# A change to a kernel

A Trainium2 kernel in raw Bass. Each change is traced through the code before it is run; then its result is given, and at the end why.

## The inputs

The reference program's inputs, by name, type and shape:

~~~text
dense_ctx: float32 [2048, 16]
ids: int32 [2048, 39]
tbl_0: float32 [1000, 16]
tbl_1: float32 [125000, 16]
tbl_2: float32 [1250, 16]
tbl_3: float32 [12500, 16]
tbl_4: float32 [125000, 16]
tbl_5: float32 [1000, 16]
tbl_6: float32 [1000, 16]
tbl_7: float32 [125000, 16]
tbl_8: float32 [1250, 16]
tbl_9: float32 [1250, 16]
tbl_10: float32 [125000, 16]
tbl_11: float32 [125000, 16]
tbl_12: float32 [1000, 16]
tbl_13: float32 [12500, 16]
tbl_14: float32 [1250, 16]
tbl_15: float32 [12500, 16]
tbl_16: float32 [1000, 16]
tbl_17: float32 [1000, 16]
tbl_18: float32 [125000, 16]
tbl_19: float32 [1000, 16]
tbl_20: float32 [125000, 16]
tbl_21: float32 [1250, 16]
tbl_22: float32 [12500, 16]
tbl_23: float32 [1250, 16]
tbl_24: float32 [125000, 16]
tbl_25: float32 [1000, 16]
tbl_26: float32 [12500, 16]
tbl_27: float32 [12500, 16]
tbl_28: float32 [1000, 16]
tbl_29: float32 [12500, 16]
tbl_30: float32 [12500, 16]
tbl_31: float32 [1000, 16]
tbl_32: float32 [125000, 16]
tbl_33: float32 [125000, 16]
tbl_34: float32 [1000, 16]
tbl_35: float32 [12500, 16]
tbl_36: float32 [12500, 16]
tbl_37: float32 [12500, 16]
tbl_38: float32 [1000, 16]
W_top1: float32 [272, 512]
b_top1: float32 [512]
W_top2: float32 [512, 256]
b_top2: float32 [256]
W_top3: float32 [256, 1]
L0_rec_w0: float32 [39, 39, 128]
L0_rec_w1: float32 [39, 64, 128]
L0_rec_w2: float32 [39, 64, 128]
L0_rec_b0: float32 [128]
L0_rec_b1: float32 [128]
L0_rec_b2: float32 [128]
~~~

## The kernel

This version passes the check below. Parts that the changes do not touch are left out, as marked.

~~~python
import numpy as np
import concourse.bass as bass
from concourse import mybir
from concourse.alu_op_type import AluOpType as ALU
from contextlib import ExitStack
BATCH, FIELDS, DIM = 2048, 39, 16
MAPS = 128
HALF = MAPS // 2
ROWS = 128
GROUPS = BATCH // ROWS
CHAN = DIM // 2
COLS = ROWS * CHAN
BANK = 512
CHUNKS = 2 * GROUPS
SHIFTS = FIELDS // 2 + 1
PER0 = 3
N0 = -(-SHIFTS // PER0)
N1 = -(-FIELDS // 2)
TILES = N1 + N0 + N1
TRIPLE = FIELDS * PER0
PERIODS = 2
FLAT = FIELDS * DIM
TURNED = -(-FLAT // 128)
PIECE = 2
PIECES = N1 // PIECE
RING0 = 4
D1, D2, D3, DENSE = 272, 512, 256, 16
CTX = 64 + DENSE
PAIRED = range(0, N1)
SQUARED = range(N1, N1 + N0)
LAST = range(N1 + N0, TILES)
PLAN = "PFPFPFPFDPFDPFDPFDVV" "FFFFFFF" "PFPFPFPFDPFDPFDPFDFV"
SPLIT, ON_DVE = "VDP", "VD"
NP, NH = 8, 5
LATE = 2
LZ = 4
SUB, SUB_D = 3, 2
KEEP_AT = 30
SUM01_AT, SUM2_AT = N1 + LZ + 2, N1 + 1
TURN_AT, COPY_AT, WRITE_AT, GATHER_AT = 13, 15, 16, 20
EARLY_BLOCKS = 3
BLOCKS = [range(FIELDS)[128 // DIM * q:128 // DIM * (q + 1)] for q in range(TURNED)]
STAGE_AT = 13
OFFSET, AFTER = 3, 12
TOP_TILES, FEATS_TILES = 8, 12
CAST_AT, TURN_TOP_AT = 41, 42
def layer_of(j):
    return 1 if j in PAIRED else 0 if j in SQUARED else 2
def rows_of(j):
    if j in SQUARED:
        u = j - N1
        return FIELDS * min(PER0, SHIFTS - PER0 * u)
    t = j if j in PAIRED else j - N1 - N0
    return HALF * min(2, FIELDS - 2 * t)
def stacked(j):
    return PLAN[j] == "V" and rows_of(j) == HALF
def rank(j, kinds):
    return sum(PLAN[i] in kinds for i in range(j))
def slot(j, kinds, ring):
    short = -rank(TILES, kinds) % ring
    whole = rank(TILES, kinds) - short * (ring - 1)
    assert whole >= 0
    r = rank(j, kinds)
    return r % ring if r < whole else (r - whole) % (ring - 1)
def pairs():
    firsts, taken = [], set()
    for j in [*PAIRED[:-2], *LAST[:-2]]:
        if j not in taken and "D" not in PLAN[j:j + 2] and slot(j + 1, PLAN, NP) == slot(j, PLAN, NP) + 1:
            firsts.append(j)
            taken |= {j, j + 1}
    return firsts
def earlier(j, kinds, ring):
    for back, upto in ((0, j), (1, TILES)):
        for i in reversed(range(upto)):
            if PLAN[i] in kinds and slot(i, kinds, ring) == slot(j, kinds, ring):
                return back, i
def gather_slots():
    free = [p for p in range(GATHER_AT + 1, 2 * TILES) if PLAN[p % TILES] != "P"]
    among = [p for p in free if p % TILES in SQUARED]
    rest = [p for p in free if p % TILES not in SQUARED]
    need = FIELDS - len(among)
    return sorted(among + [rest[i * len(rest) // need] for i in range(need)])
GATHERS = gather_slots()
DOUBLED = pairs()
FIRST_D = [next((j for j in of if PLAN[j] == "D"), None) for of in (PAIRED, LAST)]
assert all(PLAN[j] != "D" or j + SUB_D <= of[-1] for of in (PAIRED, LAST) for j in of)
class Turn:
    def __init__(self, loop, plus):
        self.loop, self.plus = loop, plus
        self.fixed, self.odd = loop is None, plus % 2
    def shift(self, n):
        return Turn(self.loop, self.plus + n)
    def number(self):
        return self.plus
    def real(self):
        return not self.fixed or 0 <= self.plus < CHUNKS
    def count(self, per, plus):
        return self.linear(2 * per, per * self.plus + plus)
    def group(self, per, plus):
        return self.linear(per, per * (self.plus // 2) + plus)
    def linear(self, per, plus):
        return plus if self.fixed else self.loop * per + plus
def turns(engine, emit, loops=GROUPS - 1):
    for j in range(TILES):
        emit(Turn(None, -1), j)
    for p in range(2 * TILES + OFFSET):
        emit(Turn(None, p // TILES), p % TILES)
    with engine.Fori(1, loops) as g:
        for p in range(OFFSET, OFFSET + 2 * TILES):
            emit(Turn(g, p // TILES), p % TILES)
    for p in range(2 * loops * TILES + OFFSET, CHUNKS * TILES + AFTER):
        emit(Turn(None, p // TILES), p % TILES)
def build(nc, a, out):
    f32, f32r, i32 = mybir.dt.float32, mybir.dt.float32r, mybir.dt.int32
    ACT, AX = mybir.ActivationFunctionType, mybir.AxisListType
    ALL = "FVDP"
    plan_f = PLAN.count("F")
    plan_r = TILES - plan_f
    x_periods = nc.dram_tensor("x_periods", (GROUPS, PERIODS, FLAT, ROWS), f32, kind="Internal").ap()
    kept = nc.dram_tensor("features", (GROUPS, 128, 2 * ROWS), f32, kind="Internal").ap()
    ctx = ExitStack()
    with ctx:
        def sb(name, shape, dt=f32):
            return ctx.enter_context(nc.sbuf_tensor(name, shape, dt))
        def ps(name, banks):
            return ctx.enter_context(nc.psum_tensor(name, [128, banks * BANK], f32))
        def sem(name):
            return ctx.enter_context(nc.semaphore(name))
        with nc.sbuf_tensor("spread_r", [128, N1, COLS], f32r) as spread_r:
# ... lines 130 to 148 left out
        with nc.sbuf_tensor("low", [128, NP, COLS], f32r) as low:
            pass
        prod = sb("prod", [128, NP, COLS])
        high = sb("high", [128, NH, COLS], f32r)
        zacc = [ps("zacc_a", 2), ps("zacc_b", 2)]
        maps1, maps2 = ps("maps1", 2), ps("maps2", 2)
# ... lines 155 to 174 left out
        s_thrice = sem("s_thrice")
        s_shifted = [sem(f"s_shifted{u}") for u in range(N0)]
        s_spread = [sem(f"s_spread{q}") for q in range(PIECES)]
        s_prod = sem("s_prod")
        s_square = sem("s_square")
        s_round = sem("s_round")
        s_lowv = sem("s_lowv")
        s_lowp = sem("s_lowp")
        s_mm = sem("s_mm")
# ... lines 184 to 206 left out
        s_out = sem("s_out")
        def n_kind(turn, j, kinds):
            at_start = sum(PLAN[i] in kinds for i in SQUARED)
            if turn.fixed and turn.number() < 0:
                return rank(j, kinds) - rank(N1, kinds)
            if turn.fixed and turn.number() == CHUNKS - 1 and j in LAST:
                return turn.count(rank(TILES, kinds), rank(j, kinds))
            return turn.count(rank(TILES, kinds), at_start + rank(j, kinds))
        def low_done(turn, j):
            if PLAN[j] == "P":
                return s_lowp, n_kind(turn, j, "P") + 1
            return s_lowv, n_kind(turn, j, ON_DVE) + 1
        def made(turn, j):
            if PLAN[j] == "D":
                return zacc[(turn.odd + 1) % 2]
            return prod[:, slot(j, ALL, NP), :]
        def n_tile(turn, j, plus=0):
            if turn.fixed and turn.number() < 0:
                return j - N1 + plus
            missing = N0 - LATE if turn.fixed and turn.number() == CHUNKS - 1 and j in LAST else 0
            return turn.count(TILES, N0 + LATE + j - missing + plus)
        def n_late(turn, j):
            return n_tile(turn, j, LATE)
        def tail(of):
            split = [j for j in of if PLAN[j] in SPLIT]
            return split[-1] if split and split[-1] + LATE >= of[-1] else None
        def n_whole(turn, of):
            end = tail(of)
            extra = 1 + (0 if end is None else end + LATE - of[-1])
            return n_tile(turn, of[-1], extra)
        def step_back(turn, j, n):
            for _ in range(n):
                j -= 1
                if j < 0:
                    turn, j = turn.shift(-1), TILES - 1
                    if turn.fixed and turn.number() < 0:
                        return None
                if not has(turn, j):
                    return None
            return turn, j
        def n_prod(turn, j):
            return turn.count(2 * N1, j if j in PAIRED else j - N0)
        def n_square(turn, j):
            return turn.shift(1).count(N0, j - N1)
        def has(turn, j):
            if j in SQUARED:
                return turn.shift(1).real()
            return turn.real()
        def before(turn, j, kinds, ring):
            back, i = earlier(j, kinds, ring)
            then = turn.shift(-back) if back else turn
            if then.fixed and not has(then, i):
                return before(then, i, kinds, ring) if then.number() >= 0 or i in LAST else None
            return then, i
        staged = spread[:, :, :].rearrange("p t c -> p (t c)")
        def stage(first, n):
            at_ = STAGE_AT * COLS + first * MAPS
            assert at_ + n * MAPS <= N1 * COLS
            return staged[:, at_:at_ + n * MAPS].rearrange("p (t s) -> p t s", s=MAPS)
        st0a, st0b = stage(0, N0), stage(N0, N0)
        st1, st2 = stage(2 * N0, N1), stage(2 * N0 + N1, N1)
        at = [0]
        staged_r = spread_r[:, :, :].rearrange("p t c -> p (t c)")
        def mlp(parts, n):
            at[0] += n
            assert at[0] <= N1 * COLS
            return staged[0:parts, at[0] - n:at[0]], staged_r[0:parts, at[0] - n:at[0]]
        def cut(views, shape):
            return [v.rearrange("p (t n) -> p t n", t=shape) for v in views]
# ... lines 276 to 293 left out
        def mlp_bank(k):
            return zacc[k % 4 // 2][:, k % 2 * BANK:(k % 2 + 1) * BANK]
        w0, w1, w2 = a["L0_rec_w0"], a["L0_rec_w1"], a["L0_rec_w2"]
        PER = BANK // ROWS
        FULL = N1 - 1
        block = ctx.enter_context(nc.Block())
        def staged_tile(j):
            rows = rows_of(j)
            return (st1[0:rows, j, :] if j in PAIRED else st0a[0:rows, j - N1, :] if j in SQUARED
                    else st2[0:rows, j - N1 - N0, :])
        later_split = [j for j in [*PAIRED, *LAST] if PLAN[j] != "F"][24:]
        early_tiles = [j for j in [*PAIRED, *LAST] if j not in later_split]
        late_tiles = [*SQUARED, *later_split]
        def weight_home(j):
            tiles = early_tiles if j in early_tiles else late_tiles
            r = [i for i in tiles if PLAN[i] != "F"].index(j)
            return [*zacc, maps1][r // 8][:, r % 8 * MAPS:(r % 8 + 1) * MAPS]
        def first_bank(q):
            return q % 2 * BANK
        def w0_run(start, n):
            return w0.rearrange("h k s -> (h k) s")[start:start + (n - 1) * (FIELDS + 1) + 1:FIELDS + 1, :]
        @block.sync
        def _(sp):
# ... lines 317 to 327 left out
            def load_w0(runs):
                for u, s, lo, hi in runs:
                    f, g = (lo - s) % FIELDS, (lo + PER0 * u) % FIELDS
                    sp.dma_start(st0a[s * FIELDS + lo:s * FIELDS + hi, u, :], w0_run(f * FIELDS + g, hi - lo)
                                 ).then_inc(s_wload, 16)
            whole = (TURNED - 1) * 128
            def group_of(n):
                return n.group(1, 0)
            def write_x(n):
                sp.wait_ge(s_x, n.group(1, 1))
                for k in range(PERIODS):
                    to = x_periods[bass.ds(group_of(n), 1), k, :, :]
                    sp.dma_start(to[:, 0:whole, :].rearrange("g (q p) b -> (g p) q b", p=128), x[:, 0:TURNED - 1, :]
                                 ).then_inc(s_written, 16)
                    sp.dma_start(to[:, whole:FLAT, :].rearrange("g p b -> (g p) b"), x[0:FLAT - whole, TURNED - 1, :]
                                 ).then_inc(s_written, 16)
            def period(n, first, rows):
                flat = x_periods[bass.ds(group_of(n), 1), :, :, :].rearrange("g k (f d) b -> (g k f) (d b)", d=DIM)
                return flat[first:first + rows, n.odd * COLS:(n.odd + 1) * COLS]
            def load_shifted(n, u):
                for s in range(rows_of(N1 + u) // FIELDS):
                    sp.dma_start(shifted[s * FIELDS:(s + 1) * FIELDS, u % RING0, :], period(n, PER0 * u, FIELDS)
                                 ).then_inc(s_shifted[u], 16)
            def load_first(n):
                if n.fixed and n.number() < 2:
                    sp.wait_ge(s_first_w, 16 * PERIODS * TURNED)
                else:
                    sp.wait_ge(s_written, n.group(32 * PERIODS, 0))
                for s in range(PER0):
                    sp.dma_start(x_thrice[s * FIELDS:(s + 1) * FIELDS, :], period(n, FIELDS - s, FIELDS)
                                 ).then_inc(s_thrice, 16)
                for u in range(RING0):
                    load_shifted(n, u)
            def load_spread(n, q):
                for h in range(2):
                    first = h * FIELDS + 2 * PIECE * q + h
                    tiles = len(range(2 * PIECE * q + h, min(FIELDS, 2 * PIECE * (q + 1)), 2))
                    src = period(n, first, 2 * tiles - 1)[0:2 * tiles - 1:2, :]
                    sp.dma_start(spread[h * HALF:(h + 1) * HALF, PIECE * q:PIECE * q + tiles, :],
                                 src.unsqueeze(0).to_broadcast([HALF, tiles, COLS])).then_inc(s_spread[q], 16)
            def write_block(q):
                rows = min(128, FLAT - 128 * q)
                if q < TURNED - 1:
                    sp.wait_ge(s_first_x, q + 1)
                else:
                    sp.wait_ge(s_x, 1)
                for k in range(PERIODS):
                    sp.dma_start(x_periods[0, k, 128 * q:128 * q + rows, :], x[0:rows, q, :]).then_inc(s_first_w, 16)
            third = -(-len(W0_RUNS) // EARLY_BLOCKS)
            for q in range(TURNED):
                load_w0(W0_RUNS[third * q:third * (q + 1)])
                write_block(q)
                if q < EARLY_BLOCKS:
                    sp.wait_ge(s_first_w, 16 * PERIODS * (q + 1))
                    for piece in (2 * q, 2 * q + 1):
                        load_spread(Turn(None, 0), piece)
            def load_top():
                wt1, wt2 = a["W_top1"], a["W_top2"]
                loads = [
                    (m_w1[0:HALF, 0, :], wt1[HALF:2 * HALF, :]), (m_w1[HALF:128, 0, :], wt1[0:HALF, :]),
                    (m_w1[:, 1, :], wt1[MAPS:2 * MAPS, :]), (m_w1d, wt1[2 * MAPS:D1, :]),
                    (m_ident, a["ident"]),
                    (m_dense, a["dense_ctx"].rearrange("(g p) e -> p g e", p=128)),
                    (m_w2, wt2.rearrange("(t p) n -> p t n", p=128)),
                    (m_w3, a["W_top3"].rearrange("(t p) o -> p (t o)", p=128)),
                    (m_b1, a["b_top1"].rearrange("(t p) -> p t", p=128)),
                    (m_b2, a["b_top2"].rearrange("(t p) -> p t", p=128)),
                ]
                assert len(loads) == MLP_LOADS
                for dst, src in loads:
                    sp.dma_start(dst, src, allow_slow_non_contiguous=True).then_inc(s_mlp, 16)
            def load_features(n):
                sp.wait_ge(s_kept, 16 * PER * (n + 1))
                sp.dma_start(m_feats[:, PER * n:PER * (n + 1), :, :].rearrange("p g w b -> p g (w b)"),
                             kept[PER * n:PER * (n + 1), :, :].rearrange("g p c -> p g c")).then_inc(s_feats[n], 16)
            def emit(turn, j):
                nxt, after = turn.shift(1), turn.shift(2)
                if turn.fixed and turn.number() == -1 and j == 0:
                    load_first(nxt)
                if j == WRITE_AT and not turn.odd and after.real():
                    write_x(after)
                u = j - N1 - 1 + RING0
                if RING0 <= u < N0 and nxt.real():
                    sp.wait_ge(s_square, nxt.count(N0, u - RING0 + 1))
                    load_shifted(nxt, u)
                if turn.fixed and turn.number() == -1 and j == SQUARED[-1]:
                    sp.wait_ge(s_prep, 1)
                    for q in range(2 * EARLY_BLOCKS, PIECES):
                        load_spread(nxt, q)
                if j == SQUARED[-1] and after.real():
                    sp.wait_ge(s_square, nxt.count(N0, N0))
                    load_first(after)
                if turn.fixed and turn.number() == CHUNKS - 1:
                    if j == LAST[TOP_TILES - 1] + 1:
                        sp.wait_ge(s_prod, n_prod(turn, LAST[TOP_TILES - 1]) + 1)
                        load_top()
                    if j == LAST[FEATS_TILES - 1] + 1:
                        sp.wait_ge(s_prod, n_prod(turn, LAST[FEATS_TILES - 1]) + 1)
                        for n in range(3):
                            load_features(n)
                q = (j - LAST[0]) // PIECE
                if j in LAST and (j - LAST[0]) % PIECE == PIECE - 1 and turn.real() and nxt.real():
                    sp.wait_ge(s_prod, n_prod(turn, j) + 1)
                    load_spread(nxt, q)
            turns(sp, emit, GROUPS - 2)
            sp.wait_ge(s_feat, 2 * GROUPS)
            sp.dma_start(kept[GROUPS - 1, :, :], feat[:, :, :].rearrange("p w b -> p (w b)")).then_inc(s_kept, 16)
            load_features(3)
            sp.wait_ge(s_hc, 28)
            sp.dma_start(out.rearrange("b o -> o b"), m_y[0:1, :]).then_inc(s_out, 16)
            sp.wait_ge(s_out, 16)
        @block.gpsimd
        def _(pool):
            tables = [a[f"tbl_{f}"] for f in range(FIELDS)]
            nc.gpsimd.memset(mark[:, :], 0.0).then_inc(s_mark, 1)
            def gather(first, last, of=None):
                for f in range(first, last):
                    nc.gpsimd.indirect_dma_start(
                        out=landed[:, f, :], out_offset=None, in_=tables[f],
                        in_offset=bass.IndirectOffsetOnAxis(ap=rows_id[:, f:f + 1], axis=0),
                    ).then_inc(of or s_gather, 16)
            def touch():
                nc.gpsimd.tensor_tensor(mark[:, 0:1], mark[:, 0:1], mark[:, 1:2], ALU.add).then_inc(s_mark, 1)
            def numbers(n, group):
                pool.wait_ge(s_turned, n.group(1, 0))
                pool.wait_ge(s_mark, n.group(2, -1))
                touch()
                nc.gpsimd.tensor_copy(rows_id[:, :], all_ids[:, bass.ds(group, 1), :].rearrange("p g f -> p (g f)")
                                      ).then_inc(s_ids, 1)
                pool.wait_ge(s_ids, n.group(1, 0))
                pool.wait_ge(s_mark, n.group(2, 0))
                touch()
            def low_part(turn, j):
                rows, at_ = rows_of(j), slot(j, ALL, NP)
                pool.wait_ge(s_round, n_kind(turn, j, SPLIT) + 1)
                nc.gpsimd.tensor_tensor(low[0:rows, at_, :], prod[0:rows, at_, :], high[0:rows, slot(j, SPLIT, NH), :],
                                        ALU.subtract).then_inc(s_lowp, 1)
            def emit(turn, j):
                if turn.fixed and turn.number() == -1 and j == 0:
                    pool.wait_ge(s_first, 16)
                    for q, fields in enumerate(BLOCKS):
                        gather(fields[0], fields[-1] + 1, s_first_g[q])
                    pool.wait_ge(s_all, 16)
                    numbers(turn.shift(3), 1)
                    gather(0, 12)
                if PLAN[j] == "P" and has(turn, j):
                    low_part(turn, j)
                if turn.fixed and turn.number() == -1 and j in SQUARED:
                    gather(12 + 2 * (j - N1), 14 + 2 * (j - N1))
                if turn.fixed and turn.number() == 0 and j < 13:
                    gather(26 + j, 27 + j)
                if turn.fixed and turn.number() == CHUNKS - 1 and j == LAST[TOP_TILES - 1] + 1:
                    pool.wait_ge(s_prod, n_prod(turn, LAST[TOP_TILES - 1]) + 1)
                    nc.gpsimd.memset(m_wc.bitcast(f32), 0.0)
                    nc.gpsimd.memset(m_ctx.bitcast(f32), 0.0).then_inc(s_gaps, 1)
                fetched = turn.shift(3 if turn.odd else 4)
                if fetched.real() and (not turn.fixed or turn.number() >= 0):
                    if j == GATHER_AT and not turn.odd:
                        numbers(fetched, fetched.group(1, 0))
                    if turn.odd * TILES + j in GATHERS:
# ... lines 488 to 495 left out
        def _(act):
            act.wait_ge(s_zero, 1)
            def load_w0(runs):
                for u, s, lo, hi in runs:
                    if (u, s) != (0, 0):
                        f, g = (lo - s) % FIELDS, (lo + PER0 * u) % FIELDS
                        act.dma_start(st0b[s * FIELDS + lo:s * FIELDS + hi, u, :], w0_run(g * FIELDS + f, hi - lo)
                                      ).then_inc(s_wload, 16)
            def copy_block(q):
                rows = min(128, FLAT - 128 * q)
                if q < TURNED - 1:
                    act.wait_ge(s_first_t, q + 1)
                else:
                    act.wait_ge(s_turned, 1)
                nc.scalar.activation(x[0:rows, q, :], maps2[0:rows, first_bank(q):first_bank(q) + ROWS], ACT.Copy
                                     ).then_inc(s_first_x if q < TURNED - 1 else s_x, 1)
# ... lines 512 to 515 left out
            def cast_weights(tiles):
                for j in tiles:
                    rows = rows_of(j)
                    if PLAN[j] == "F":
                        last = nc.scalar.activation(w_plain[0:rows, rank(j, "F"), :], staged_tile(j), ACT.Copy)
                        continue
                    nc.scalar.activation(weight_home(j)[0:rows, :], staged_tile(j), ACT.Copy)
                    if stacked(j):
                        nc.scalar.activation(w_high[HALF:128, rank(j, SPLIT), :], staged_tile(j), ACT.Copy)
                    last = nc.scalar.activation(w_high[0:rows, rank(j, SPLIT), :], staged_tile(j), ACT.Copy)
                last.then_inc(s_cast, 1)
            act.wait_ge(s_wload12, 16 * 4)
            cast_weights([j for j in early_tiles if j in PAIRED])
# ... lines 529 to 535 left out
            def take(turn, layer):
                z = zacc[(turn.odd + {1: 0, 0: 1, 2: 0}[layer]) % 2]
                b = bias[:, layer:layer + 1]
                if layer == 2:
                    act.wait_ge(s_mm, n_whole(turn, LAST))
                    if not turn.fixed or turn.number() > 0:
                        act.wait_ge(s_sum2, turn.count(1, 0))
                    nc.scalar.activation(direct2[:, :], z[:, :], ACT.Relu, bias=b).then_inc(s_z2, 1)
                    return
                if layer == 0:
                    act.wait_ge(s_mm, n_whole(turn, SQUARED))
                    if turn.real():
                        act.wait_ge(s_prod, turn.count(2 * N1, N1))
                        act.wait_ge(s_sum01, turn.count(1, 1))
                    to, keep, s = maps1, HALF, s_z0
                else:
                    act.wait_ge(s_mm, n_whole(turn, PAIRED))
                    if not turn.fixed or turn.number() > 0:
                        act.wait_ge(s_prod, turn.count(2 * N1, 0))
                        act.wait_ge(s_sum01, turn.count(1, 0))
                    to, keep, s = maps2, 0, s_z1
                nc.scalar.activation(to[0:HALF, :], z[0:HALF, :], ACT.Relu, bias=b[0:HALF, :])
                nc.scalar.activation(to[HALF:128, :], z[0:HALF, :], ACT.Relu, bias=b[0:HALF, :])
                nc.scalar.activation(direct01[keep:keep + HALF, :], z[HALF:128, :], ACT.Relu,
                                     bias=b[HALF:128, :]).then_inc(s, 1)
            def copy_x(n):
                act.wait_ge(s_turned, n.group(1, 1))
                if n.fixed and n.number() < 4:
                    act.wait_ge(s_first_w, 16 * PERIODS * TURNED)
                else:
                    act.wait_ge(s_written, n.group(32 * PERIODS, -32 * PERIODS))
                whole = (TURNED - 1) * ROWS
                nc.scalar.activation(x[:, 0:TURNED - 1, :].rearrange("p q b -> p (q b)"), maps2[:, 0:whole], ACT.Copy)
                nc.scalar.activation(x[0:FLAT - whole, TURNED - 1, :], maps2[0:FLAT - whole, whole:whole + ROWS], ACT.Copy
                                     ).then_inc(s_x, 1)
            def cast_top():
                act.wait_ge(s_mlp, 16 * MLP_LOADS)
                act.wait_ge(s_gaps, 1)
                nc.scalar.activation(m_w1h, m_w1, ACT.Copy).then_inc(s_cast_top, 1)
                for at_ in (0, 64):
                    last = nc.scalar.activation(m_wc[at_:at_ + DENSE, :], m_w1d, ACT.Copy)
                last.then_inc(s_wc, 1)
                nc.scalar.activation(m_w2h, m_w2, ACT.Copy).then_inc(s_cast_top, 1)
            def copy_dense(i):
                act.wait_ge(s_dense, i + 1)
                for at_ in (0, 32):
                    last = nc.scalar.activation(m_ctx[at_:at_ + DENSE, i * COLS:(i + 1) * COLS],
                                                sides[i][0:DENSE, :], ACT.Copy)
                last.then_inc(s_dense_c, 1)
            def high_features(n):
                act.wait_ge(s_feats[n], 16)
                nc.scalar.activation(m_fh[:, PER * n:PER * (n + 1), :, :], m_feats[:, PER * n:PER * (n + 1), :, :],
                                     ACT.Copy).then_inc(s_fh, 1)
            def emit(turn, j):
                nxt, last = turn.shift(1), turn.shift(-1)
                if turn.fixed and turn.number() == -1 and j == 0:
                    act.wait_ge(s_const, 16 * 4)
                if PLAN[j] in SPLIT and has(turn, j):
                    h, rows = slot(j, SPLIT, NH), rows_of(j)
                    if j in SQUARED:
                        act.wait_ge(s_square, n_square(turn, j) + 1)
                    else:
                        act.wait_ge(s_prod, n_prod(turn, j) + 1)
                    was = before(turn, j, SPLIT, NH)
                    if was:
                        act.wait_ge(*low_done(*was))
                        act.wait_ge(s_mm, (n_late if stacked(was[1]) else n_tile)(*was) + 1)
                    nc.scalar.activation(high[0:rows, h, :], made(turn, j)[0:rows, :], ACT.Copy
                                         ).then_inc(s_round, 1)
                if j == COPY_AT and not turn.odd and turn.shift(2).real():
                    copy_x(turn.shift(2))
                if nxt.real() and j == N1 + N0 - 1 + LZ:
                    take(turn, 0)
                if j == N1 - 1 + LZ and turn.real():
                    take(turn, 1)
                if turn.fixed and turn.number() == CHUNKS - 1 and j == CAST_AT:
                    cast_top()
                if turn.fixed and turn.number() == CHUNKS and j == 0:
                    high_features(0)
                    copy_dense(0)
                if j == LZ - 1 and last.real():
                    take(last, 2)
                if j == KEEP_AT and not turn.odd and turn.shift(-2).real():
                    done = turn.shift(-2)
                    act.wait_ge(s_feat, done.group(2, 2))
                    act.dma_start(kept[bass.ds(done.group(1, 0), 1), :, :].rearrange("g p c -> p (g c)"),
                                  feat[:, :, :].rearrange("p w b -> p (w b)")).then_inc(s_kept, 16)
            turns(act, emit)
            copy_dense(1)
            for k, (layer, n, m) in enumerate(MLP_STEPS):
                act.wait_ge(s_h, k + 1)
                bank = mlp_bank(k)
                if layer == 1:
                    i = n % 2 * 4 + m
                    nc.scalar.activation(m_h1[:, i, :], bank, ACT.Relu, bias=m_b1[:, m:m + 1]).then_inc(s_hc, 1)
                    act.wait_ge(s_hc, k + 1)
                    nc.scalar.activation(m_h1h[:, i, :], m_h1[:, i, :], ACT.Copy).then_inc(s_h1h, 1)
                    if m == 0 and n < 3:
                        high_features(n + 1)
                elif layer == 2:
                    nc.scalar.activation(m_h2[:, n % 2 * 2 + m, :], bank, ACT.Relu, bias=m_b2[:, m:m + 1]
                                         ).then_inc(s_hc, 1)
                else:
                    nc.scalar.activation(m_y[0:1, n * BANK:(n + 1) * BANK], bank[0:1, :], ACT.Copy
                                         ).then_inc(s_hc, 1)
        @block.vector
        def _(dve):
            nc.vector.memset(st0b[:, 0, :], 0.0).then_inc(s_zero, 1)
            for j in (PAIRED[-1], LAST[-1]):
                if stacked(j):
                    nc.vector.memset(w_low[HALF:128, rank(j, SPLIT), :].bitcast(f32), 0.0)
            nc.vector.memset(sums[:, :, :, :], 0.0)
            def split_weights(tiles):
                for j in tiles:
                    if PLAN[j] != "F":
                        rows = rows_of(j)
                        nc.vector.tensor_tensor(w_low[0:rows, rank(j, SPLIT), :], weight_home(j)[0:rows, :],
                                                w_high[0:rows, rank(j, SPLIT), :], ALU.subtract)
            dve.wait_ge(s_wload, 16 * N_WLOADS)
            nc.vector.tensor_tensor(st0a[0:TRIPLE, 0:N0 - 1, :], st0a[0:TRIPLE, 0:N0 - 1, :], st0b[0:TRIPLE, 0:N0 - 1, :],
                                    ALU.add)
            fewer = rows_of(N1 + N0 - 1)
            nc.vector.tensor_tensor(st0a[0:fewer, N0 - 1, :], st0a[0:fewer, N0 - 1, :], st0b[0:fewer, N0 - 1, :],
                                    ALU.add).then_inc(s_fold, 1)
            dve.wait_ge(s_cast, 2)
            split_weights(early_tiles)
            nc.vector.memset(mark_dve[:, 0:1], 0.0).then_inc(s_fold, 1)
            dve.wait_ge(s_cast, 3)
            split_weights(late_tiles)
            nc.vector.memset(mark_dve[:, 1:2], 0.0).then_inc(s_prep, 1)
            def low_part(turn, j):
                rows = rows_of(j)
                whole, top = made(turn, j)[0:rows, :], high[0:rows, slot(j, SPLIT, NH), :]
                dve.wait_ge(s_round, n_kind(turn, j, SPLIT) + 1)
                to = high[HALF:128, slot(j, SPLIT, NH), :] if stacked(j) else low[0:rows, slot(j, ALL, NP), :]
                nc.vector.tensor_tensor(to, whole, top, ALU.subtract).then_inc(s_lowv, 1)
            def product(turn, j):
                if j - 1 in DOUBLED:
                    return
                rows, count = rows_of(j), 2 if j in DOUBLED else 1
                to = made(turn, j)[0:rows, :]
                held = [was for was in (before(turn, i, ALL, NP) for i in range(j, j + count)) if was]
                for was in held:
                    if stacked(was[1]):
                        dve.wait_ge(*low_done(*was))
                held = [was for was in held if not stacked(was[1])]
                if held:
                    late = {was: 0 if PLAN[was[1]] == "F" else LATE for was in held}
                    was = max(held, key=lambda w: w[0].plus * TILES + w[1] + late[w])
                    dve.wait_ge(s_mm, n_tile(*was, late[was]) + 1)
                if j == FIRST_D[0] and (not turn.fixed or turn.number() > 0):
                    dve.wait_ge(s_z2, turn.count(1, 0))
                if j == FIRST_D[1] and turn.shift(1).real():
                    dve.wait_ge(s_z0, turn.count(1, 2))
                if PLAN[j] == "D" and j not in FIRST_D:
                    dve.wait_ge(s_lowv, n_kind(turn, j, ON_DVE))
                if j in SQUARED:
                    u, nxt = j - N1, turn.shift(1)
                    if u == 0:
                        dve.wait_ge(s_thrice, nxt.count(16 * PER0, 16 * PER0))
                    blocks = rows // FIELDS
                    dve.wait_ge(s_shifted[u], nxt.count(16 * blocks, 16 * blocks))
                    nc.vector.tensor_tensor(to, shifted[0:rows, u % RING0, :], x_thrice[0:rows, :],
                                            ALU.mult).then_inc(s_square, 1)
                    return
                t = j if j in PAIRED else j - N1 - N0
                if j in PAIRED:
                    if t == 0:
                        dve.wait_ge(s_z0, turn.count(1, 1))
                    for i in range(t, t + count):
                        if i % PIECE == 0:
                            dve.wait_ge(s_spread[i // PIECE], turn.count(32, 32))
                elif t == 0:
                    dve.wait_ge(s_z1, turn.count(1, 1))
                maps = maps1 if j in PAIRED else maps2
                if count == 2:
                    at_ = slot(j, ALL, NP)
                    nc.vector.tensor_tensor(prod[:, at_:at_ + 2, :], spread[:, t:t + 2, :],
                                            maps[:, :].unsqueeze(1).to_broadcast([128, 2, COLS]), ALU.mult
                                            ).then_inc(s_prod, 2)
                    return
                nc.vector.tensor_tensor(to, spread[0:rows, t, :], maps[0:rows, :], ALU.mult).then_inc(s_prod, 1)
            def channel_sum(turn, which, step):
                src, ready, done = ((direct01, s_z1, s_sum01), (direct2, s_z2, s_sum2))[which]
                if step == 0:
                    dve.wait_ge(ready, turn.count(1, 1))
                    nc.vector.tensor_tensor(src[:, 0:COLS // 2], src[:, 0:COLS // 2], src[:, COLS // 2:COLS], ALU.add
                                            ).then_inc(s_half, 1)
                elif step == 1:
                    dve.wait_ge(s_half, turn.count(4, 2 * which + 1))
                    nc.vector.tensor_tensor(src[:, 0:2 * ROWS], src[:, 0:2 * ROWS], src[:, 2 * ROWS:4 * ROWS],
                                            ALU.add).then_inc(s_half, 1)
                else:
                    dve.wait_ge(s_half, turn.count(4, 2 * which + 2))
                    if not turn.odd and (not turn.fixed or turn.number() > 0):
                        dve.wait_ge(s_feat, turn.count(1, 0))
                    nc.vector.tensor_tensor(sums[:, which, turn.odd, :], src[:, 0:ROWS], src[:, ROWS:2 * ROWS],
                                            ALU.add).then_inc(done, 1)
            def feature(turn, which):
                dve.wait_ge((s_sum01, s_sum2)[which], turn.count(1, 1))
                if which == 0 and (not turn.fixed or turn.number() > 1):
                    dve.wait_ge(s_kept, turn.group(16, 0))
                nc.vector.tensor_tensor(feat[:, which, :],
                                        sums[:, which, 0, :], sums[:, which, 1, :], ALU.add).then_inc(s_feat, 1)
            def emit(turn, j):
                nxt, last = turn.shift(1), turn.shift(-1)
                if has(turn, j):
                    product(turn, j)
                for kind, behind in (("D", SUB_D), ("V", SUB)):
                    then, i = (turn, j - behind) if j >= behind else (last, j - behind + TILES)
                    if PLAN[i] == kind and has(then, i):
                        low_part(then, i)
                if turn.real() and 0 <= j - SUM01_AT < 3:
                    channel_sum(turn, 0, j - SUM01_AT)
                if turn.real() and turn.odd and j == SUM01_AT + 3:
                    feature(turn, 0)
                if turn.fixed and turn.number() == CHUNKS and j == SUB:
                    split_top()
                sum2_at = LZ + 2 if turn.fixed and turn.number() == CHUNKS else SUM2_AT
                if last.real() and 0 <= j - sum2_at < 3:
                    channel_sum(last, 1, j - sum2_at)
                if last.real() and last.odd and j == sum2_at + 3:
                    feature(last, 1)
            def low_dense(i):
                dve.wait_ge(s_dense_c, i + 1)
                cols = slice(i * COLS, (i + 1) * COLS)
                nc.vector.tensor_tensor(m_ctx[64:CTX, cols], sides[i][0:DENSE, :], m_ctx[0:DENSE, cols],
                                        ALU.subtract).then_inc(s_ctx, 1)
            def low_features(n):
                dve.wait_ge(s_fh, n + 1)
                part = slice(PER * n, PER * (n + 1))
                nc.vector.tensor_tensor(m_fl[:, part, :, :], m_feats[:, part, :, :], m_fh[:, part, :, :],
                                        ALU.subtract).then_inc(s_fl, 1)
            def split_top():
                dve.wait_ge(s_wc, 1)
                nc.vector.tensor_tensor(m_wc[32:32 + DENSE, :], m_w1d, m_wc[0:DENSE, :], ALU.subtract)
                low_features(0)
                low_dense(0)
            turns(dve, emit)
            low_dense(1)
            for n in range(4):
                for m in range(4):
                    dve.wait_ge(s_h1h, 4 * n + m + 1)
                    i = n % 2 * 4 + m
                    nc.vector.tensor_tensor(m_h1l[:, i, :], m_h1[:, i, :], m_h1h[:, i, :], ALU.subtract
                                            ).then_inc(s_h1l, 1)
                    if m == 0 and n < 3:
                        low_features(n + 1)
        @block.tensor
        def _(pe):
            def contract(turn, j):
                layer = layer_of(j)
                z = zacc[(turn.odd + {1: 0, 0: 1, 2: 0}[layer]) % 2]
                rows = rows_of(j)
                of = {1: PAIRED, 0: SQUARED, 2: LAST}[layer]
                first, last = j == of[0], j == of[-1] and tail(of) is None
                if first and layer == 1:
                    pe.wait_ge(s_z0, turn.count(1, 1))
                    if not turn.fixed or turn.number() > 0:
                        pe.wait_ge(s_z1, turn.count(1, 0))
                if first and layer == 0 and turn.real():
                    if not turn.fixed or turn.number() > 0:
                        pe.wait_ge(s_z2, turn.count(1, 0))
                if first and layer == 2:
                    pe.wait_ge(s_z1, turn.count(1, 1))
                def mm(hf, w, x, start, stop):
                    return nc.tensor.matmul(z[:, hf * BANK:(hf + 1) * BANK], w, x[:, hf * BANK:(hf + 1) * BANK],
                                            start=start, stop=stop)
                if PLAN[j] == "F":
                    if j in SQUARED:
                        pe.wait_ge(s_square, n_square(turn, j) + 1)
                    else:
                        pe.wait_ge(s_prod, n_prod(turn, j) + 1)
                    x = prod[0:rows, slot(j, ALL, NP), :]
                    for hf in range(2):
                        done = mm(hf, w_plain[0:rows, rank(j, "F"), :], x, first, last)
                else:
                    h, r = slot(j, SPLIT, NH), rank(j, SPLIT)
                    if stacked(j):
                        return None
                    pe.wait_ge(s_round, n_kind(turn, j, SPLIT) + 1)
                    for hf in range(2):
                        mm(hf, w_low[0:rows, r, :], high[0:rows, h, :], first, False)
# ... lines 819 to 821 left out
            def contract_low(turn, j):
                layer, rows = layer_of(j), rows_of(j)
                z = zacc[(turn.odd + {1: 0, 0: 1, 2: 0}[layer]) % 2]
                r = rank(j, SPLIT)
                last = j == tail({1: PAIRED, 0: SQUARED, 2: LAST}[layer])
                pe.wait_ge(*low_done(turn, j))
                x = low[0:rows, slot(j, ALL, NP), :]
                if stacked(j):
                    rows, x = 2 * HALF, high[:, slot(j, SPLIT, NH), :]
                    for hf in range(2):
                        cols = slice(hf * BANK, (hf + 1) * BANK)
                        nc.tensor.matmul(z[:, cols], w_low[:, r, :], x[:, cols], start=False, stop=False)
                for hf in range(2):
                    cols = slice(hf * BANK, (hf + 1) * BANK)
                    done = nc.tensor.matmul(z[:, cols], w_high[0:rows, r, :], x[:, cols], start=False, stop=last)
                return done
            def turn_block(q, at_):
                rows = min(128, FLAT - q * 128)
                flat = landed[:, :, :].rearrange("p f d -> p (f d)")
                return nc.tensor.transpose(maps2[0:rows, at_:at_ + ROWS], flat[:, q * 128:q * 128 + rows],
                                           ident[:, :])
            def turn_first():
                for q in range(TURNED):
                    pe.wait_ge(s_first_g[q], 16 * len(BLOCKS[q]))
                    if q > 1:
                        pe.wait_ge(s_first_x, q - 1)
                    turn_block(q, first_bank(q)).then_inc(s_first_t if q < TURNED - 1 else s_turned, 1)
            def turn_dense(i):
                if i == 0:
                    pe.wait_ge(s_mlp, 16 * MLP_LOADS)
                for n in (2 * i, 2 * i + 1):
                    for g in range(PER):
                        done = nc.tensor.matmul(
                            sides[i][0:DENSE, n % 2 * BANK + g * ROWS:n % 2 * BANK + (g + 1) * ROWS],
                            m_dense[:, PER * n + g, :], m_ident, start=g == 0, stop=g == PER - 1, skip_group_check=True)
                done.then_inc(s_dense, 1)
            def turn_x(n):
                pe.wait_ge(s_gather, n.group(16 * FIELDS, 0))
                if not n.fixed or n.number() > 2:
                    pe.wait_ge(s_prod, n.shift(-2).count(2 * N1, 0))
                nc.tensor.matmul(maps2[:, 0:2], ident[:, :], ident[:, 0:2], start=True, stop=True)
                for q in range(TURNED):
                    done = turn_block(q, q * ROWS)
                done.then_inc(s_turned, 1)
            def emit(turn, j):
# ... lines 867 to 869 left out
                if turn.fixed and turn.number() == -1 and j == N1:
                    pe.wait_ge(s_prep, 1)
                if turn.fixed and turn.number() == CHUNKS - 1 and j == TURN_TOP_AT:
                    turn_dense(0)
                if has(turn, j):
                    done = contract(turn, j)
                    then = step_back(turn, j, LATE)
                    if then and PLAN[then[1]] in SPLIT:
                        done = contract_low(*then)
                    done.then_inc(s_mm, 1)
                if turn.fixed and (turn.number(), j) in (
                        (-1, SQUARED[-1]), (CHUNKS - 1, PAIRED[-1]), (CHUNKS - 1, TILES - 1)):
                    for i in range(j - LATE + 1, j + 1):
                        if PLAN[i] in SPLIT:
                            done = contract_low(turn, i)
                        else:
                            done = nc.tensor.matmul(zacc[1 if j in SQUARED else 0][0:2, 0:2], ident[0:2, 0:2], ident[0:2, 0:2],
                                                    start=True, stop=True)
                        done.then_inc(s_mm, 1)
                if j == TURN_AT and not turn.odd and turn.shift(2).real():
                    turn_x(turn.shift(2))
            turns(pe, emit)
            turn_dense(1)
            for k, (layer, n, m) in enumerate(MLP_STEPS):
# ... lines 894 to 897 left out
                if layer == 1:
                    if k == 2:
                        pe.wait_ge(s_z2, CHUNKS)
                    if m == 0:
                        pe.wait_ge(s_fl, n + 1)
# ... lines 903 to 927 left out
MLP_LOADS = 10
MLP_STEPS = [(layer, n, m) for layer, n in ((1, 0), (1, 1), (2, 0), (1, 2), (3, 0), (2, 1), (1, 3), (3, 1), (2, 2),
                                            (2, 3), (3, 2), (3, 3)) for m in range({1: 4, 2: 2, 3: 1}[layer])]
def w0_runs():
    runs = []
    for j in range(SHIFTS):
        u, s = divmod(j, PER0)
        cuts = sorted({0, s, FIELDS - PER0 * u, FIELDS})
        runs += [(u, s, lo, hi) for lo, hi in zip(cuts, cuts[1:])]
    return runs
W0_RUNS = w0_runs()
N_WLOADS = 2 * len(W0_RUNS) - sum(u == s == 0 for u, s, _, _ in W0_RUNS)
def kernel(**inputs):
# ... lines 941 to 946 left out
    for name, x in given.items():
        arrays[f"in_{name}"] = x
        args[name] = nc.dram_tensor(f"in_{name}", x.shape, mybir.dt.from_np(x.dtype), kind="ExternalInput").ap()
    out = nc.dram_tensor("out", (BATCH, 1), mybir.dt.float32, kind="ExternalOutput").ap()
# ... lines 951 to 953 left out
~~~

## The check

Each version is built for the chip and then run in the instruction-level simulator with its race detector on. The run must end, and the outputs must be finite and agree with the reference within bounds. A version can fail by a data race, a semaphore race, a deadlock, NaN or inf, wrong values, a read of memory that it has not written, or a refusal by the build. The simulator fills memory that was never written with NaN and refuses most reads of bytes that still belong to an earlier tile. The race detector takes semaphore waits and drains, with what follows from them, as order. Queue order serves between TensorE's matmuls and transposes, except in the row-tile case below; on another engine it does not order a compute instruction's write after an earlier compute instruction's read, whatever the distance. It also counts as data races, when nothing orders them, two engines on one PSUM bank and 32-partition quadrant, reads included; two matmuls from different row tiles of one tiling mode into one bank and quadrant; and two Pool instructions in which different Q7 cores both read or both write the same 16 partitions, the cores being counted from each operand's start partition. A wait on an engine's compute instruction covers its earlier compute instructions. Most reads of SBUF or PSUM bytes last written under another tensor's name are refused, padding included.

## Change 1, to the kernel above

~~~diff
--- before.py
+++ after.py
@@ -29,16 +29,17 @@
 PAIRED = range(0, N1)
 SQUARED = range(N1, N1 + N0)
 LAST = range(N1 + N0, TILES)
-PLAN = "PFPFPFPFDPFDPFDPFDVV" "FFFFFFF" "PFPFPFPFDPFDPFDPFDFV"
+PLAN = "FVFPPPFPFFDPFDVFFPFV" "FFFFFFF" "FPFFFVPFDPVFDPPDFPFV"
 SPLIT, ON_DVE = "VDP", "VD"
-NP, NH = 8, 5
+NP, NH = 8, 4
 LATE = 2
-LZ = 4
+RELU0_AT, RELU1_AT, RELU2_AT = N1 + N0 - 1 + 3, N1 - 1 + 2, 3
 SUB, SUB_D = 3, 2
 KEEP_AT = 30
-SUM01_AT, SUM2_AT = N1 + LZ + 2, N1 + 1
+SUM01_AT, SUM2_AT = 27, 14
 TURN_AT, COPY_AT, WRITE_AT, GATHER_AT = 13, 15, 16, 20
 EARLY_BLOCKS = 3
+FIRST_AT = 46
 BLOCKS = [range(FIELDS)[128 // DIM * q:128 // DIM * (q + 1)] for q in range(TURNED)]
 STAGE_AT = 13
 OFFSET, AFTER = 3, 12
@@ -414,9 +415,6 @@
                     sp.wait_ge(s_prep, 1)
                     for q in range(2 * EARLY_BLOCKS, PIECES):
                         load_spread(nxt, q)
-                if j == SQUARED[-1] and after.real():
-                    sp.wait_ge(s_square, nxt.count(N0, N0))
-                    load_first(after)
                 if turn.fixed and turn.number() == CHUNKS - 1:
                     if j == LAST[TOP_TILES - 1] + 1:
                         sp.wait_ge(s_prod, n_prod(turn, LAST[TOP_TILES - 1]) + 1)
@@ -429,6 +427,9 @@
                 if j in LAST and (j - LAST[0]) % PIECE == PIECE - 1 and turn.real() and nxt.real():
                     sp.wait_ge(s_prod, n_prod(turn, j) + 1)
                     load_spread(nxt, q)
+                if j == FIRST_AT and after.real():
+                    sp.wait_ge(s_square, nxt.count(N0, N0))
+                    load_first(after)
             turns(sp, emit, GROUPS - 2)
             sp.wait_ge(s_feat, 2 * GROUPS)
             sp.dma_start(kept[GROUPS - 1, :, :], feat[:, :, :].rearrange("p w b -> p (w b)")).then_inc(s_kept, 16)
@@ -604,16 +605,16 @@
                                          ).then_inc(s_round, 1)
                 if j == COPY_AT and not turn.odd and turn.shift(2).real():
                     copy_x(turn.shift(2))
-                if nxt.real() and j == N1 + N0 - 1 + LZ:
+                if nxt.real() and j == RELU0_AT:
                     take(turn, 0)
-                if j == N1 - 1 + LZ and turn.real():
+                if j == RELU1_AT and turn.real():
                     take(turn, 1)
                 if turn.fixed and turn.number() == CHUNKS - 1 and j == CAST_AT:
                     cast_top()
                 if turn.fixed and turn.number() == CHUNKS and j == 0:
                     high_features(0)
                     copy_dense(0)
-                if j == LZ - 1 and last.real():
+                if j == RELU2_AT and last.real():
                     take(last, 2)
                 if j == KEEP_AT and not turn.odd and turn.shift(-2).real():
                     done = turn.shift(-2)
@@ -751,7 +752,7 @@
                     feature(turn, 0)
                 if turn.fixed and turn.number() == CHUNKS and j == SUB:
                     split_top()
-                sum2_at = LZ + 2 if turn.fixed and turn.number() == CHUNKS else SUM2_AT
+                sum2_at = 6 if turn.fixed and turn.number() == CHUNKS else SUM2_AT
                 if last.real() and 0 <= j - sum2_at < 3:
                     channel_sum(last, 1, j - sum2_at)
                 if last.real() and last.odd and j == sum2_at + 3:
~~~

### Trace

1. The hunks, in order.
 - The constants. `PLAN` moves tiles between F, V, D and P. `NH` goes 5 to 4, so `high` has four slots. The Relu positions become 29, 21 and 3 (0: 26+3, 1: 19+2, 2: 3), `SUM01_AT` 27, `SUM2_AT` 14. `FIRST_AT = 46` is new. Touched: slots of `high`, `w_plain`/`w_high`/`w_low` indices, `zacc` as home of D products, and `s_round`, `s_lowv`, `s_lowp`, `s_mm`.
 - SP: `load_first(after)` leaves `j == SQUARED[-1]` (26) with its `s_square` wait.
 - SP: the same block returns at j = 46, after `load_spread`. Touched: `x_thrice`, `shifted`.
 - ACT: `take` runs at the new positions 29 and 21; for layer 2 it stays at 3.
 - DVE: `sum2_at` in the final turn is 6, the same number as `LZ + 2`.

2. Basic numbers. N1 = 20, N0 = 7, TILES = 47. The new plan by tile: V at 1, 14, 19, 32, 37, 46; D at 10, 13, 35, 39, 42; P at 3, 4, 5, 7, 11, 17, 28, 33, 36, 40, 41, 44; the other 24 are F. The split count is 23 (it was 25). The plan has 20 + 7 + 20 = 47 letters, so indexing holds.

3. Do the weight homes still fit? `later_split` takes `[24:]` of 23 tiles, so it is empty. `early_tiles` then reaches r = 22, and `[*zacc, maps1][2]` at columns 6·128 is inside 1024. `cast_weights(late_tiles)` has seven F tiles, so `last` is defined. `split_weights(late_tiles)` does nothing, and the `memset` with `s_prep` still follows `s_cast >= 3`. This closes.

4. Does `stacked` still leave a `done` to increment? For 19 and 46 `contract` returns None, so the tile two before must be split. `PLAN[17]` = P and `PLAN[44]` = P. In turn 31 at j = 19 the loop meets i = 18 = F and issues the small matmul into `zacc[0][0:2, 0:2]`, where the old plan had V. D products of turn 31 (odd) live in `zacc[0]`. PE has passed `low_done` of tile 13 at position 15, and DVE's next D there (35) first waits `s_mm` for tile 27, which is later on PE. Closed by `dve.wait_ge(s_mm, n_tile(*was, late[was]) + 1)`.

5. Slots of `high`. 23 % 4 leaves short = 1, whole = 20. Slot 0: 1, 7, 14, 32, 37, 42. Slot 1: 3, 10, 17, 33, 39, 44. Slot 2: 4, 11, 19, 35, 40, 46. Slot 3: 5, 13, 28, 36, 41. The smallest gap is 5 (36 to 41, 46 to 4 of the next turn). ACT waits `low_done(*was)` and `s_mm`, and DVE's low part of a V runs at +3, before ACT needs the slot. The ring alone causes no cycle and no unordered overwrite.

6. Doubled products. Slots in `prod` are j % 8 below 40, then 0 to 6. Pairs: (0,1), (2,3), (4,5), (6,7), (8,9), (11,12), (14,15), (16,17), (27,28), (29,30), (32,33), (36,37), (40,41), (43,44). Tile 38 is followed by D, so 38 is not a first and tile 39 gets its own product.

7. Order of `s_lowv`. DVE runs the low part of a D at position j + 2 and of a V at j + 3. Positions in one turn: 1 at 4, 10 at 12, 13 at 15, 14 at 17, 19 at 22, 32 at 35, 35 at 37, 37 at 40, 39 at 41, 42 at 44, 46 at 2 of the next turn. This is rank order, so the counts name the right tiles.

8. Can each D product meet its own `s_lowv` wait? The line is `if PLAN[j] == "D" and j not in FIRST_D: dve.wait_ge(s_lowv, n_kind(turn, j, ON_DVE))`. `FIRST_D` is [10, 35], so it applies at 13, 39 and 42.
 - j = 13, turn 0: V/D tiles below 13 are 1 and 10, so the wait is 2. Low parts at 4 and 12 are issued before. It passes.
 - j = 39, turn 0: V/D tiles below 39 are 1, 10, 13, 14, 19, 32, 35, 37, so the wait is `count(11, 8)` = 8. Before DVE's position 39 it has issued low parts of 1, 10, 13, 14, 19, 32, 35: seven. Tile 37 is V, and `("V", SUB)` issues it at position 40.
 
9. Can anything else raise `s_lowv` to 8? Its only increment in the printed DVE block, which is whole, is `low_part`'s `.then_inc(s_lowv, 1)`. Turn -1 adds none, since `has` is true only for the seven F squares there. Pool increments `s_lowp`. The eighth increment therefore lies behind the blocked wait on the same in-order DVE queue: within `emit`, `product(turn, j)` comes first, and position 40 follows 39. DVE stands still at turn 0, tile 39.
 In the old plan D tiles stood at 8, 11, 14, 17 and 28 + 7, 38, 41, 44 with no V between two D tiles of a layer, so the count never included a V that had not reached +3.

10. Does j = 42 matter? It waits 9, and tile 39's low part is at 41. It would pass, but is never reached.

11. Could a race come before turn 0, tile 39? D 35 waits `s_z0 >= 2`; ACT's `take(turn, 0)` at 29 waits `s_mm` through tile 26 and `s_sum01 >= 1`, which DVE gives at 29. `take(turn, 1)` at 21 needs PE position 21, where `contract_low(19)` runs. PE's first write to layer 0's `zacc` at 20 waits `s_square`, which follows DVE's low part of 13 at 15. All ordered.

12. The SP move. At turn -1, j = 46 `load_first` for turn 1 waits `s_square >= 7`, so `x_thrice` and `shifted` have been read. DVE needs them only at turn 0, position 20. SP reaches it after only satisfiable waits. No fault. The late sums (27 to 29, feature at 30; 14 to 16, feature at 17) keep the order of `s_half`.

13. Space. `high` loses one 4 KiB slot, `w_high` and `w_low` shrink by two tiles, `w_plain` grows by two. No growth in total. Some lines of `contract` and PE's `emit` are left out; the finding does not rest on them.

14. Weighing. The one fault found is the wait of step 8, which only its own queue's later instruction can meet. It is certain on every schedule and is met in the first full turn; no earlier race was found. The forecast is a deadlock.

Verdict before the run: it deadlocks (chance of passing: 2 in 100).

### Result

The version deadlocked.

~~~text
DeadlockException: Deadlock detected!
simulate(): machine quiescent with 43 timeline(s) still parked — deadlock:
  core 0 I-1244: parked on SemWait { wait: SyncWait { sync_type: semaphore, id: 143, ant_name: Some("s_round"), wait_mode: sem_ge_imm, wait_value: Some(19), wait_reg: None }, receive_overhead_ns: 35 }
  core 0 I-1914: parked on SemWait { wait: SyncWait { sync_type: semaphore, id: 141, ant_name: Some("s_prod"), wait_mode: sem_ge_imm, wait_value: Some(33), wait_reg: None }, receive_overhead_ns: 4 }
  core 0 I-230: parked on SemWait { wait: SyncWait { sync_type: semaphore, id: 141, ant_name: Some("s_prod"), wait_mode: sem_ge_imm, wait_value: Some(34), wait_reg: None }, receive_overhead_ns: 0 }
  core 0 I-3038: parked on SemWait { wait: SyncWait { sync_type: semaphore, id: 144, ant_name: Some("s_lowv"), wait_mode: sem_ge_imm, wait_value: Some(8), wait_reg: None }, receive_overhead_ns: 7 }
  core 0 I-4209: parked on SemWait { wait: SyncWait { sync_type: semaphore, id: 143, ant_name: Some("s_round"), wait_mode: sem_ge_imm, wait_value: Some(18), wait_reg: None }, receive_overhead_ns: 29 }
[cut]
~~~

## Trying a fix

Steps 8 and 9 name it: I-3038, parked on `s_lowv` at 8, is DVE at turn 0, tile 39. The repair must still wait for the previous D's low part, tile 35 (count 7), without counting V tile 37. `low_done` supplies that threshold and leaves `PLAN` alone.

~~~diff
--- before.py
+++ after.py
@@ -690,5 +690,5 @@
                     dve.wait_ge(s_z0, turn.count(1, 2))
                 if PLAN[j] == "D" and j not in FIRST_D:
-                    dve.wait_ge(s_lowv, n_kind(turn, j, ON_DVE))
+                    dve.wait_ge(*low_done(turn, max(i for i in range(j) if PLAN[i] == "D")))
                 if j in SQUARED:
                     u, nxt = j - N1, turn.shift(1)
~~~

Tile 39 now waits for 7, and the seventh low part is issued at position 37. Tiles 13 and 42 keep 2 and 9. The previous D's low part is the last read of `zacc` before the overwrite, so order is kept. No semaphore or space changes. Later turns and the tail, never reached before, could hide a fault in the moved Relus or in left-out lines; the printed waits recounted there close, so passing is likely. Chance of passing: 85 in 100.

The patched version passed the check.

The pass confirms that the replaced wait lets DVE past tile 39 and that no second fault shows in later turns or the tail; it was not run on a chip. The patch cures the fault and gives up no part of the change: each D product not in `FIRST_D` still waits for the previous D's low part. Such counts also need low parts in rank order, which holds here because no V directly precedes a D.

## Why change 1 failed

The rule, taken from the code: a wait on a count must not include an increment that lies behind it on the same in-order queue. Before the change no V stood between two D tiles of one layer, which kept the line harmless. The Trainium skill's page "Debugging Trainium Hangs" names unsatisfiable waits as a cause of hangs, so a chip would hang too (not run).

The trace in hindsight. Steps 8 and 9 decided it, and both hold. The result confirms that no earlier wait blocks before that tile, as steps 11 and 12 argued. It does not test the final turn discussed in step 4; the patched version, which shares that plan, does so in the simulator. Step 13's sizes of `w_high`, `w_low` and `w_plain` rest on left-out allocations.

To carry over. When a plan string reorders tiles whose semaphore increments come at different delays, recount each wait of the form "all earlier ones" against the increments already issued on the waiting engine's own queue at that position.
